# A change to a kernel

A Trainium2 kernel in Tile. Each change is traced through the code before it is run; then its result is given, and at the end why.

## The inputs

From the reference program:

~~~python
kernel_name = 'mk_prb_d2_jaxref_r4_6b225a'
~~~

The reference program's inputs, by name, type and shape:

~~~text
L0_attn_x: float32 [2, 2048, 256]
L0_attn_c_attn_w: float32 [256, 768]
L0_attn_c_attn_b: float32 [768]
L0_attn_c_proj_w: float32 [256, 256]
L0_attn_c_proj_b: float32 [256]
L0_ffn_ln_g: float32 [256]
L0_ffn_ln_b: float32 [256]
L0_ffn_abel_w: float32 [256, 256]
L0_ffn_abel_b: float32 [256]
L0_ffn_gate_w_moe: float32 [256, 8]
L0_ffn_gate_b_moe: float32 [8]
L0_ffn_w1: float32 [8, 256, 1024]
L0_ffn_b1: float32 [8, 1024]
L0_ffn_w2: float32 [8, 1024, 256]
L0_ffn_b2: float32 [8, 256]
L0_ffn_gens: float32 [3, 256, 256]
L0_ffn_mix_w: float32 [512, 1]
L0_ffn_mix_b: float32 [1]
L1_attn_in_proj_w: float32 [1024, 256]
L1_attn_conv_w: float32 [512, 1, 4]
L1_attn_conv_b: float32 [512]
L1_attn_x_proj_w: float32 [48, 512]
L1_attn_dt_proj_w: float32 [512, 16]
L1_attn_dt_proj_b: float32 [512]
L1_attn_A_log: float32 [512, 16]
L1_attn_D: float32 [512]
L1_attn_out_proj_w: float32 [256, 512]
L1_ffn_weight: float32 [256, 256]
L1_ffn_alpha: float32 [1]
L1_ffn_bias: float32 [256]
~~~

## The kernel

This version passes the check below. Parts that the changes do not touch are left out, as marked.

~~~python
from contextlib import ExitStack
import numpy as np
import concourse.bass as bass
import concourse.tile as tile
from concourse import mybir
from concourse.masks import make_identity
from concourse._compat import with_exitstack
F32 = mybir.dt.float32
AF = mybir.ActivationFunctionType
ALU = mybir.AluOpType
AX = mybir.AxisListType
PSUM = bass.MemoryType.PSUM
DRAM = bass.MemoryType.DRAM
P = 128
B = 2
S = 2048
D = 256
NT = B * S // P
TPB = S // P
CH = 512
H = 16
HS = 16
NG = 4
E = 8
# ... lines 25 to 27 left out
NB = DI // P
# ... lines 29 to 32 left out
BIG = 3.0e38
TERMS = 15
THETA = 2.0
SQUARINGS = 18
# ... lines 37 to 39 left out
def _place(table, sizes):
    at = 0
    for name, n in sizes:
        table[name] = (at, at + n)
        at += n
    return at
NCOLS = _place(
    _COLS,
    [
        ("bq", NG),
        ("bk", NG),
# ... lines 51 to 60 left out
NROWS = _place(
    _ROWS,
    [
        ("bv", D),
# ... lines 65 to 69 left out
        ("bias", D),
        ("abel_b", D),
        ("thr", SQUARINGS),
# ... lines 73 to 76 left out
def tile_model(ctx: ExitStack, tc: tile.TileContext, t, out):
    nc = tc.nc
    const = ctx.enter_context(tc.tile_pool(name="const", bufs=1))
# ... lines 80 to 83 left out
    def col(name):
        a, z = _COLS[name]
        return cols[:, a:z]
    def row(name):
        a, z = _ROWS[name]
        return rows[:, a:z]
    ident = const.tile([P, P], F32, name="ident")
    make_identity(nc, ident)
    ones = const.tile([P, P], F32, name="ones")
    nc.gpsimd.memset(ones, 1.0)
    xa = const.tile([P, NT, D], F32, name="xa")
    rot = const.tile([P, 2, D], F32, name="rot")
    def rstd_of(pool, mv, n, name):
        r = pool.tile([P, n], F32, tag="rstd", name=name)
        nc.vector.tensor_scalar(r, mv[:, :, 1], EPS, None, ALU.add)
        nc.scalar.activation(r, r, AF.Sqrt)
        nc.vector.reciprocal(r, r)
        return r
    def stats_of(pool, src, n, name):
        st = pool.tile([P, n, 6], F32, tag="st", name=f"st_{name}")
        mv = pool.tile([P, n, 2], F32, tag="mv", name=f"mv_{name}")
        for i in range(n):
            nc.vector.bn_stats(st[:, i, :], src[:, i, :])
            nc.vector.bn_aggr(mv[:, i, :], st[:, i, :])
        return mv
    def normalised(pool, src, mv, r, n, tag, name):
        y = pool.tile([P, n, D], F32, tag=tag, name=name)
        for i in range(n):
            nc.vector.tensor_scalar(
                y[:, i, :], src[:, i, :], mv[:, i, 0:1], r[:, i : i + 1], ALU.subtract, ALU.mult
            )
        return y
    x_tiles = t["x"].rearrange("(n p) d -> p n d", p=P)
# ... lines 117 to 124 stand in the diff
                name="pa_ps", bufs=4, space=PSUM
            ) as pa_ps:
                for c in range(NCH):
                    xg = xa[:, c * QT : (c + 1) * QT, :]
                    nc.sync.dma_start(xg, x_tiles[:, c * QT : (c + 1) * QT, :])
                for c in range(NCH):
                    xg = xa[:, c * QT : (c + 1) * QT, :]
                    mv = stats_of(pa, xg, QT, f"a{c}")
                    r = rstd_of(pa, mv, QT, f"ra{c}")
                    n1 = normalised(pa, xg, mv, r, QT, "n1", f"n1_{c}")
                    mv2 = stats_of(pa, n1, QT, f"b{c}")
                    r2 = rstd_of(pa, mv2, QT, f"rb{c}")
                    n2 = normalised(pa, n1, mv2, r2, QT, "n2", f"n2_{c}")
                    for k in range(2):
                        p1 = pa_ps.tile([P, CH], F32, tag="tr", name=f"p1_{c}_{k}")
                        p2 = pa_ps.tile([P, CH], F32, tag="tr", name=f"p2_{c}_{k}")
                        for i in range(QT):
                            ds = slice(k * P, (k + 1) * P)
                            nc.tensor.transpose(p1[:, i * P : (i + 1) * P], n1[:, i, ds], ident)
# ... lines 144 to 163 stand in the diff
    eye = pool.tile([P, 2, D], F32, tag="eye", bufs=1, name="eye")
    nc.gpsimd.memset(eye, 0.0)
    for k in range(2):
        nc.gpsimd.tensor_copy(eye[:, k, k * P : (k + 1) * P], ident)
    def product(lt, r, name):
        ps = ps_pool.tile([P, 2, D], F32, tag="misc", name=name)
        for m in range(2):
            for k in range(2):
                nc.tensor.matmul(
                    ps[:, m, :],
                    lhsT=lt[:, k, m * P : (m + 1) * P],
                    rhs=r[:, k, :],
                    start=(k == 0),
                    stop=(k == 1),
                )
        return ps
    def transposed(r, tag, bufs, name):
        ps = ps_pool.tile([P, 2, D], F32, tag="misc", name=f"{name}_ps")
        for m in range(2):
            for k in range(2):
                nc.tensor.transpose(
                    ps[:, k, m * P : (m + 1) * P], r[:, m, k * P : (k + 1) * P], ident
                )
        rt = pool.tile([P, 2, D], F32, tag=tag, bufs=bufs, name=name)
        nc.scalar.copy(rt, ps)
        return rt
    left = None
    for g in range(3):
        a = pool.tile([P, 2, D], F32, tag="ga", bufs=1, name=f"ga{g}")
        nc.sync.dma_start(a, t["gens"][g])
        at = pool.tile([P, 2, D], F32, tag="gat", bufs=1, name=f"gat{g}")
        nc.sync.dma_start(at, t["gens_t"][g])
        ab = pool.tile([P, 2, D], F32, tag="r", bufs=2, name=f"ab{g}")
        nc.scalar.activation(ab, a, AF.Abs)
        ps = ps_pool.tile([P, 2, D], F32, tag="misc", name=f"nrm{g}")
        for k in range(2):
            nc.tensor.matmul(ps[:, 0, :], lhsT=ones, rhs=ab[:, k, :], start=(k == 0), stop=(k == 1))
        norm = pool.tile([P, 1], F32, tag="norm", bufs=1, name=f"norm{g}")
        nc.vector.tensor_reduce(norm, ps[:, 0, :], AX.X, ALU.max)
        yield
        on = pool.tile([P, SQUARINGS], F32, tag="on", bufs=1, name=f"on{g}")
        nc.vector.tensor_scalar(on, row("thr"), norm, None, ALU.is_lt)
        off = pool.tile([P, SQUARINGS], F32, tag="off", bufs=1, name=f"off{g}")
        nc.vector.tensor_scalar(off, on, -0.5, 1.0, ALU.mult, ALU.add)
        down = pool.tile([P, SQUARINGS], F32, tag="down", bufs=1, name=f"down{g}")
        nc.vector.tensor_tensor_scan(down, off, off, 1.0, ALU.mult, ALU.bypass)
        scale = down[:, SQUARINGS - 1 : SQUARINGS]
        nc.vector.tensor_scalar(off, on, -1.0, 1.0, ALU.mult, ALU.add)
        fine = pool.tile([P, 2], F32, tag="fine", bufs=1, name=f"fine{g}")
        nc.vector.tensor_scalar(fine[:, 0:1], norm, NAN_NORM, None, ALU.is_lt)
        nc.vector.reciprocal(fine[:, 1:2], fine[:, 0:1])
        nc.vector.tensor_tensor(fine[:, 0:1], fine[:, 0:1], fine[:, 1:2], ALU.mult)
        nc.vector.tensor_tensor(on[:, 0:1], on[:, 0:1], fine[:, 0:1], ALU.mult)
        nc.vector.tensor_tensor(off[:, 0:1], off[:, 0:1], fine[:, 0:1], ALU.mult)
        yield
        nc.vector.tensor_scalar(at, at, scale, None, ALU.mult)
        nc.vector.tensor_scalar(a, a, scale, 1.0 / TERMS, ALU.mult, ALU.mult)
        r = pool.tile([P, 2, D], F32, tag="r", bufs=2, name=f"r{g}")
        nc.vector.tensor_tensor(r, a, eye, ALU.add)
        yield
        for k in range(TERMS - 1, 0, -1):
            ps = product(at, r, f"h{g}_{k}")
            r = pool.tile([P, 2, D], F32, tag="r", bufs=2, name=f"r{g}_{k}")
            nc.vector.scalar_tensor_tensor(r, ps, 1.0 / k, eye, ALU.mult, ALU.add)
            yield
        rt = transposed(r, "rt", 1, f"rt{g}")
        yield
        for i in range(SQUARINGS):
            j = SQUARINGS - 1 - i
            ps = product(rt, r, f"q{g}_{i}")
            keep = pool.tile([P, 2, D], F32, tag="ga", bufs=1, name=f"keep{g}_{i}")
            nc.scalar.activation(keep, r, AF.Copy, scale=off[:, j : j + 1])
            r = pool.tile([P, 2, D], F32, tag="r", bufs=2, name=f"r{g}_q{i}")
            nc.vector.scalar_tensor_tensor(r, ps, on[:, j : j + 1], keep, ALU.mult, ALU.add)
            yield
            if i < SQUARINGS - 1:
                rt = transposed(r, "rt", 1, f"rt{g}_{i}")
                yield
        if g == 0:
            left = transposed(r, "left", 1, "left0")
        elif g == 1:
            ps = product(r, left, "left1_ps")
            left = pool.tile([P, 2, D], F32, tag="left", bufs=1, name="left1")
            nc.scalar.copy(left, ps)
        else:
            ps = product(left, r, "rot_ps")
            nc.scalar.copy(rot, ps)
        yield
def attention(tc, t, col, row, ident, ones, xn1T, xa, rot):
# ... lines 253 to 454 stand in the diff
    QT = CH // P
    with ExitStack() as ctx:
        mp = ctx.enter_context(tc.tile_pool(name="mo", bufs=1))
        moeT = mp.tile([P, 2, B * S], F32, name="moeT")
        aw = mp.tile([P, 2, D], F32, name="aw")
        nc.sync.dma_start(aw, t["abel_w"])
        with ExitStack() as c1:
            gp = c1.enter_context(tc.tile_pool(name="mo_g", bufs=1))
            wp = c1.enter_context(tc.tile_pool(name="mo_w", bufs=2))
            hp = c1.enter_context(tc.tile_pool(name="mo_h", bufs=2))
            ps_h = c1.enter_context(tc.tile_pool(name="mo_ph", bufs=3, space=PSUM))
            ps_o = c1.enter_context(tc.tile_pool(name="mo_po", bufs=3, space=PSUM))
            ps_m = c1.enter_context(tc.tile_pool(name="mo_pm", bufs=2, space=PSUM))
            gw = gp.tile([P, 2, E], F32, name="gw")
            nc.sync.dma_start(gw, t["gate_w"])
            b2 = gp.tile([E, D], F32, name="b2")
            nc.sync.dma_start(b2, t["b2"])
            ps = ps_m.tile([P, NT, E], F32, tag="misc", name="lg_ps")
            for n in range(NT):
                for k in range(2):
                    nc.tensor.matmul(
                        ps[:, n, :],
                        lhsT=xn2T[:, k, n * P : (n + 1) * P],
                        rhs=gw[:, k, :],
                        start=(k == 0),
                        stop=(k == 1),
                    )
            full = [P, NT, E]
            lg = gp.tile(full, F32, name="lg")
            nc.vector.tensor_tensor(lg, ps, row("gate_b").unsqueeze(1).to_broadcast(full), ALU.add)
            iota = row("iota").unsqueeze(1).to_broadcast(full)
            late = gp.tile([P, E], F32, name="late")
            nc.vector.tensor_scalar(late, row("iota"), float(E), None, ALU.add)
            late = late.unsqueeze(1).to_broadcast(full)
            tmp = gp.tile(full, F32, name="tmp")
            best, picks = [], []
            for i in range(2):
                m = gp.tile([P, NT], F32, name=f"best{i}")
                nc.vector.tensor_reduce(m, lg, AX.X, ALU.max)
                nc.vector.tensor_tensor(
                    tmp, lg, m.unsqueeze(2).to_broadcast(full), ALU.is_equal
                )
                nc.vector.tensor_scalar(tmp, tmp, -float(E), None, ALU.mult)
                nc.vector.tensor_tensor(tmp, tmp, late, ALU.add)
                at = gp.tile([P, NT], F32, name=f"at{i}")
                nc.vector.tensor_reduce(at, tmp, AX.X, ALU.min)
                pick = gp.tile(full, F32, name=f"pick{i}")
                nc.vector.tensor_tensor(
                    pick, iota, at.unsqueeze(2).to_broadcast(full), ALU.is_equal
                )
                best.append(m)
                picks.append(pick)
                if i == 0:
                    nc.vector.tensor_scalar(tmp, pick, -BIG, None, ALU.mult)
                    nc.vector.tensor_tensor(lg, lg, tmp, ALU.add)
            w2nd = gp.tile([P, NT], F32, name="w2nd")
            nc.vector.tensor_tensor(w2nd, best[1], best[0], ALU.subtract)
            nc.scalar.activation(w2nd, w2nd, AF.Exp)
            w1st = gp.tile([P, NT], F32, name="w1st")
            nc.vector.tensor_scalar(w1st, w2nd, 1.0, None, ALU.add)
            nc.vector.reciprocal(w1st, w1st)
            nc.vector.tensor_tensor(w2nd, w2nd, w1st, ALU.mult)
            for pick, wt in zip(picks, (w1st, w2nd)):
                nc.vector.tensor_tensor(pick, pick, wt.unsqueeze(2).to_broadcast(full), ALU.mult)
            nc.vector.tensor_tensor(lg, picks[0], picks[1], ALU.add)
            wT = gp.tile([E, B * S], F32, name="wT")
            for c in range(NCH):
                ps = ps_m.tile([E, CH], F32, tag="misc", name=f"wT_{c}")
                for i in range(QT):
                    nc.tensor.transpose(ps[:, i * P : (i + 1) * P], lg[:, c * QT + i, :], ident)
# ... lines 525 to 527 left out
            nc.gpsimd.affine_select(
                out=one,
                in_=one,
                pattern=[[-1, E], [0, P]],
                compare_op=ALU.not_equal,
                fill=1.0,
                base=0,
                channel_multiplier=1,
            )
            for e in range(E):
# ... lines 538 to 541 left out
                for c in range(NCH):
                    cs = slice(c * CH, (c + 1) * CH)
                    hT = hp.tile([P, NF, CH], F32, tag="hT", name=f"hT_{e}_{c}")
                    for f in range(NF):
                        ph = ps_h.tile([P, CH], F32, tag="h", name=f"h_{e}_{c}_{f}")
                        for k in range(2):
                            nc.tensor.matmul(
                                ph,
                                lhsT=w1[:, k, f * P : (f + 1) * P],
                                rhs=xn2T[:, k, cs],
# ... lines 552 to 554 left out
                        nc.scalar.activation(
                            hT[:, f, :], ph, AF.Gelu, bias=col("b1")[:, e * NF + f : e * NF + f + 1]
                        )
                    pw = ps_m.tile([P, CH], F32, tag="misc", name=f"w_{e}_{c}")
                    nc.tensor.matmul(pw, lhsT=one[:, e, :], rhs=wT[:, cs], start=True, stop=True)
                    wb = hp.tile([P, CH], F32, tag="wb", name=f"wb_{e}_{c}")
                    nc.scalar.copy(wb, pw)
                    for d in range(2):
                        po = ps_o.tile([P, CH], F32, tag="o", name=f"o_{e}_{c}_{d}")
                        for f in range(NF):
                            nc.tensor.matmul(
                                po,
# ... lines 567 to 572 left out
                        nc.vector.tensor_tensor(ow, po, wb, ALU.mult)
                        if e == 0:
                            pb = ps_m.tile([P, CH], F32, tag="misc", name=f"b2_{c}_{d}")
                            nc.tensor.matmul(
                                pb, lhsT=b2[:, d * P : (d + 1) * P], rhs=wT[:, cs], start=True, stop=True
                            )
                            nc.vector.tensor_tensor(moeT[:, d, cs], ow, pb, ALU.add)
                        else:
                            nc.vector.tensor_tensor(moeT[:, d, cs], moeT[:, d, cs], ow, ALU.add)
        with ExitStack() as c2:
            fp = c2.enter_context(tc.tile_pool(name="mo_f", bufs=2))
            ps_f = c2.enter_context(tc.tile_pool(name="mo_pf", bufs=6, space=PSUM))
            W = 4
            for n0 in range(0, NT, W):
                both = fp.tile([P, W, 2, D], F32, tag="both", name=f"both_{n0}")
                for c in range(W // 2):
                    pa = ps_f.tile([P, 2, D], F32, tag="f", name=f"pa_{n0}_{c}")
                    pn = ps_f.tile([P, 2, D], F32, tag="f", name=f"pn_{n0}_{c}")
                    for i in range(2):
                        at = (n0 + 2 * c + i) * P
                        for k in range(2):
                            nc.tensor.matmul(
                                pa[:, i, :],
                                lhsT=xn2T[:, k, at : at + P],
# ... lines 597 to 600 left out
                        nc.tensor.matmul(
                            pa[:, i, :], lhsT=ones[0:1, :], rhs=row("abel_b")[0:1, :], start=False, stop=True
                        )
                        for k in range(2):
                            nc.tensor.matmul(
                                pn[:, i, :],
                                lhsT=moeT[:, k, at : at + P],
                                rhs=rot[:, k, :],
# ... lines 609 to 611 left out
                    nc.scalar.activation(both[:, 2 * c : 2 * c + 2, 0, :], pa, AF.Gelu)
                    nc.vector.tensor_copy(both[:, 2 * c : 2 * c + 2, 1, :], pn)
                mixed = fp.tile([P, W, 2 * D], F32, tag="mixed", name=f"mixed_{n0}")
                nc.vector.tensor_tensor(
                    mixed,
                    both.rearrange("p w s d -> p w (s d)"),
                    row("mix_w").unsqueeze(1).to_broadcast([P, W, 2 * D]),
                    ALU.mult,
                )
                g = fp.tile([P, W], F32, tag="g", name=f"g_{n0}")
                nc.vector.tensor_reduce(g, mixed, AX.X, ALU.add)
                nc.scalar.activation(g, g, AF.Sigmoid, bias=row("mix_b"))
                diff = fp.tile([P, W, D], F32, tag="diff", name=f"diff_{n0}")
                nc.gpsimd.tensor_tensor(diff, both[:, :, 1, :], both[:, :, 0, :], ALU.subtract)
                nc.vector.tensor_tensor(diff, diff, g.unsqueeze(2).to_broadcast([P, W, D]), ALU.mult)
                nc.gpsimd.tensor_tensor(diff, diff, both[:, :, 0, :], ALU.add)
                nc.vector.tensor_tensor(xa[:, n0 : n0 + W, :], xa[:, n0 : n0 + W, :], diff, ALU.add)
def state_space(tc, t, col, row, ident, ones, xa, out_tiles, stats_of, rstd_of):
    nc = tc.nc
    NC = S // CH
    QT = CH // P
    NPER = 2
    with ExitStack() as ctx:
        w = ctx.enter_context(tc.tile_pool(name="ss_w", bufs=1))
        one = ctx.enter_context(tc.tile_pool(name="ss_1", bufs=1))
        two = ctx.enter_context(tc.tile_pool(name="ss_2", bufs=2))
        bcp = ctx.enter_context(tc.tile_pool(name="ss_bc", bufs=2))
        wk = ctx.enter_context(tc.tile_pool(name="ss_k", bufs=5))
        dr = ctx.enter_context(tc.tile_pool(name="ss_d", bufs=2, space=DRAM))
        ps_y = ctx.enter_context(tc.tile_pool(name="ss_py", bufs=1, space=PSUM))
        ps_m = ctx.enter_context(tc.tile_pool(name="ss_pm", bufs=4, space=PSUM))
# ... lines 643 to 651 left out
        nc.scalar.activation(a_neg, col("a_log"), AF.Exp)
        nc.vector.tensor_scalar(a_neg, a_neg, -1.0, None, ALU.mult)
        wt = w.tile([P, 2, D], F32, name="wt")
        nc.sync.dma_start(wt, t["weight"])
        tern = w.tile([P, 2, D], F32, name="tern")
        nc.scalar.activation(tern, wt, AF.Abs)
        part = w.tile([P, 1], F32, name="part")
        nc.vector.tensor_reduce(part, tern, AX.XY, ALU.add)
        ps = ps_m.tile([P, 1], F32, tag="mm", name="absum")
        nc.tensor.matmul(ps, lhsT=ones, rhs=part, start=True, stop=True)
        lim = w.tile([P, 2], F32, name="lim")
        nc.vector.tensor_scalar(lim[:, 0:1], ps, 1.0 / (D * D), 0.7, ALU.mult, ALU.mult)
        nc.vector.tensor_scalar(lim[:, 1:2], lim[:, 0:1], -1.0, None, ALU.mult)
        nc.vector.tensor_scalar(tern, wt, lim[:, 0:1], None, ALU.is_gt)
        nc.vector.tensor_scalar(wt, wt, lim[:, 1:2], None, ALU.is_lt)
        nc.vector.tensor_tensor(tern, tern, wt, ALU.subtract)
        nc.vector.tensor_scalar(tern, tern, row("alpha"), None, ALU.mult)
        mvs, rs = [], []
        for c in range(NT // QT):
            mv = w.tile([P, QT, 2], F32, name=f"mv3_{c}")
            st = one.tile([P, QT, 6], F32, tag="st", bufs=2, name=f"st3_{c}")
            xg = xa[:, c * QT : (c + 1) * QT, :]
            for i in range(QT):
                nc.vector.bn_stats(st[:, i, :], xg[:, i, :])
                nc.vector.bn_aggr(mv[:, i, :], st[:, i, :])
            r = w.tile([P, QT], F32, name=f"r3_{c}")
            nc.vector.tensor_scalar(r, mv[:, :, 1], EPS, None, ALU.add)
            nc.scalar.activation(r, r, AF.Sqrt)
            nc.vector.reciprocal(r, r)
            mvs.append(mv)
            rs.append(r)
        carry, tail = [], []
        for b in range(B):
            cr = w.tile([P, DS, NB], F32, name=f"carry{b}")
            nc.gpsimd.memset(cr, 0.0)
            carry.append(cr)
            tl = w.tile([P, NB, DC - 1], F32, name=f"tail{b}")
            nc.gpsimd.memset(tl, 0.0)
            tail.append(tl)
        def work(name):
            return wk.tile([P, NB, CH], F32, tag="wk", name=name)
        for c in range(NC):
            for b in range(B):
                u = f"{b}_{c}"
                g = b * NC + c
                n0 = g * QT
                xg = xa[:, n0 : n0 + QT, :]
                n3 = one.tile([P, QT, D], F32, tag="n3", name=f"n3_{u}")
                for i in range(QT):
                    nc.vector.tensor_scalar(
# ... lines 702 to 706 left out
                        ALU.mult,
                    )
                nc.gpsimd.tensor_tensor(
                    xg, xg, row("bias").unsqueeze(1).to_broadcast([P, QT, D]), ALU.add
                )
                xnT = two.tile([P, 2, CH], F32, tag="xnT", name=f"xnT_{u}")
                for k in range(2):
                    ps = ps_m.tile([P, CH], F32, tag="mm", name=f"tr_{u}_{k}")
                    for i in range(QT):
                        nc.tensor.transpose(
                            ps[:, i * P : (i + 1) * P], n3[:, i, k * P : (k + 1) * P], ident
                        )
                    nc.scalar.copy(xnT[:, k, :], ps)
# ... lines 720 to 722 left out
                for m in range(2 * NB):
                    ps = ps_m.tile([P, CH], F32, tag="mm", name=f"in_{u}_{m}")
# ... lines 725 to 732 left out
                    if m < NB:
                        nc.scalar.copy(xr[:, m, DC - 1 :], ps)
# ... lines 735 to 737 left out
                for m in range(NB):
                    cw = col("conv_w")[:, m * DC : (m + 1) * DC]
                    nc.vector.tensor_scalar(
# ... lines 741 to 743 left out
                        col("conv_b")[:, m : m + 1],
                        ALU.mult,
                        ALU.add,
                    )
                    for k in range(1, DC):
                        nc.vector.scalar_tensor_tensor(
                            cv[:, m, :], xr[:, m, k : k + CH], cw[:, k : k + 1], cv[:, m, :], ALU.mult, ALU.add
# ... lines 751 to 754 left out
                ps = ps_m.tile([DR + 2 * DS, CH], F32, tag="mm", name=f"xp_{u}")
# ... lines 756 to 764 left out
                for m in range(NB):
                    ps = ps_m.tile([P, CH], F32, tag="mm", name=f"dt_{u}_{m}")
# ... lines 767 to 769 left out
                    nc.scalar.activation(
                        dt[:, m, :], ps, AF.Identity, bias=col("dt_b")[:, m : m + 1]
                    )
                s1, s2 = work(f"s1_{u}"), work(f"s2_{u}")
                nc.vector.scalar_tensor_tensor(s1, dt, -1.0, dt, ALU.mult, ALU.max)
                nc.scalar.activation(s1, s1, AF.Exp, scale=-1.0)
                nc.vector.tensor_scalar(s2, s1, 1.0, None, ALU.add)
# ... lines 777 to 779 left out
                nc.vector.scalar_tensor_tensor(dt, dt, 0.0, s2, ALU.max, ALU.add)
                dx = two.tile([P, NB, CH], F32, tag="dx", name=f"dx_{u}")
                nc.gpsimd.tensor_tensor(dx, dt, xs, ALU.mult)
                y = ps_y.tile([P, NB, CH], F32, tag="y", name=f"y_{u}")
                bc = None
                for n in range(DS):
# ... lines 786 to 794 left out
                    for m in range(NB):
                        nc.scalar.activation(
                            da[:, m, :], dt[:, m, :], AF.Exp, scale=a_neg[:, m * DS + n : m * DS + n + 1]
                        )
                    nc.vector.tensor_tensor(uh, dx, bc[:, 0, i : i + 1, :].to_broadcast(full), ALU.mult)
                    hh = work(f"hh_{u}_{n}")
                    for m in range(NB):
                        nc.vector.tensor_tensor_scan(
                            hh[:, m, :], da[:, m, :], uh[:, m, :], carry[b][:, n, m : m + 1], ALU.mult, ALU.add
                        )
                    nc.scalar.copy(carry[b][:, n, :], hh[:, :, CH - 1])
                    nc.gpsimd.tensor_tensor(hh, hh, bc[:, 1, i : i + 1, :].to_broadcast(full), ALU.mult)
                    for m in range(NB):
                        nc.tensor.matmul(
                            y[:, m, :], lhsT=ident, rhs=hh[:, m, :], start=(n == 0), stop=(n == DS - 1)
# ... lines 810 to 816 left out
                for h in range(2):
                    ps = ps_m.tile([P, 2, D], F32, tag="mm", name=f"out_{u}_{h}")
                    for i in range(2):
                        at = slice((2 * h + i) * P, (2 * h + i + 1) * P)
# ... lines 821 to 840 left out
def _layout(i):
# ... lines 842 to 844 left out
    qkv, qkv_b = f["L0_attn_c_attn_w"], f["L0_attn_c_attn_b"]
# ... lines 846 to 853 left out
    bk = spread(qkv_b[None, D : 2 * D]).reshape(NG, NG, 32)
# ... lines 855 to 909 left out
~~~

## The check

Each version is built for the chip and then run in the instruction-level simulator with its race detector on. The run must end, and the outputs must be finite and agree with the reference within bounds. A version can fail by a data race, a semaphore race, a deadlock, NaN or inf, wrong values, a read of memory that it has not written, or a refusal by the build. The simulator fills memory that was never written with NaN and refuses most reads of bytes that still belong to an earlier tile. Tile gives a tile its slot at its first write; tiles of one tag take their slots in the order in which the code first writes them, while other ready work may be reordered; a deadlock over slots is found when the kernel is built.

## Change 1, to the kernel above

~~~diff
--- before.py
+++ after.py
@@ -117,8 +117,8 @@
     out_tiles = out.rearrange("(n p) d -> p n d", p=P)
     QT = CH // P
     NCH = NT // QT
-    with tc.tile_pool(name="x2", bufs=1) as x2p:
-        xn2T = x2p.tile([P, 2, B * S], F32, name="xn2T")
+    with tc.tile_pool(name="x2", bufs=1, space=DRAM) as x2p:
+        xn2_d = x2p.tile([P, 2, B * S], F32, name="xn2_d")
         with tc.tile_pool(name="x1", bufs=1) as x1p:
             xn1T = x1p.tile([P, 2, B * S], F32, name="xn1T")
             with tc.tile_pool(name="pa", bufs=2) as pa, tc.tile_pool(
@@ -144,20 +144,27 @@
                             nc.tensor.transpose(p2[:, i * P : (i + 1) * P], n2[:, i, ds], ident)
                         cs = slice(c * CH, (c + 1) * CH)
                         nc.scalar.copy(xn1T[:, k, cs], p1)
+                        x2 = pa.tile([P, CH], F32, tag="x2", name=f"x2_{c}_{k}")
                         nc.vector.tensor_scalar(
-                            xn2T[:, k, cs],
+                            x2,
                             p2,
                             col("ln_g")[:, k : k + 1],
                             col("ln_b")[:, k : k + 1],
                             ALU.mult,
                             ALU.add,
                         )
+                        nc.sync.dma_start(xn2_d[:, k, cs], x2)
                     nc.gpsimd.tensor_tensor(xg, xg, n1, ALU.add)
                     nc.gpsimd.tensor_tensor(
                         xg, xg, row("b_proj").unsqueeze(1).to_broadcast([P, QT, D]), ALU.add
                     )
             attention(tc, t, col, row, ident, ones, xn1T, xa, rot)
-        experts(tc, t, col, row, ident, ones, xn2T, xa, rot)
+        with tc.tile_pool(name="x2s", bufs=1) as x2s:
+            xn2T = x2s.tile([P, 2, B * S], F32, name="xn2T")
+            for c in range(NCH):
+                cs = slice(c * CH, (c + 1) * CH)
+                nc.sync.dma_start(xn2T[:, :, cs], xn2_d[:, :, cs])
+            experts(tc, t, col, row, ident, ones, xn2T, xa, rot)
     state_space(tc, t, col, row, ident, ones, xa, out_tiles, stats_of, rstd_of)
 def exponentials(tc, t, row, ident, ones, pool, ps_pool, rot):
     nc = tc.nc
@@ -253,202 +260,299 @@
     nc = tc.nc
     NJ = S // CH
     QT = CH // P
+    HC = CH // 2
+    BF = mybir.dt.bfloat16
     with ExitStack() as ctx:
         w = ctx.enter_context(tc.tile_pool(name="at_w", bufs=1))
-        qkv = ctx.enter_context(tc.tile_pool(name="at_qkv", bufs=2))
+        qk = ctx.enter_context(tc.tile_pool(name="at_qk", bufs=3))
+        vp = ctx.enter_context(tc.tile_pool(name="at_v", bufs=2))
         pp = ctx.enter_context(tc.tile_pool(name="at_p", bufs=3))
         sm = ctx.enter_context(tc.tile_pool(name="at_s", bufs=2))
         ex = ctx.enter_context(tc.tile_pool(name="at_e", bufs=1))
-        ps_s = ctx.enter_context(tc.tile_pool(name="at_ps", bufs=2, space=PSUM))
-        ps_v = ctx.enter_context(tc.tile_pool(name="at_pv", bufs=2, space=PSUM))
-        ps_m = ctx.enter_context(tc.tile_pool(name="at_pm", bufs=2, space=PSUM))
+        ps_s = ctx.enter_context(tc.tile_pool(name="at_ps", bufs=3, space=PSUM))
+        ps_v = ctx.enter_context(tc.tile_pool(name="at_pv", bufs=1, space=PSUM))
+        ps_m = ctx.enter_context(tc.tile_pool(name="at_pm", bufs=1, space=PSUM))
         wq = w.tile([P, 2, NG, P], F32, name="wq")
         nc.sync.dma_start(wq, t["wq"])
         wk = w.tile([P, 2, NG, P], F32, name="wk")
         nc.sync.dma_start(wk, t["wk"])
         wv = w.tile([P, 2, D], F32, name="wv")
         nc.sync.dma_start(wv, t["wv"])
-        wo = w.tile([P, NG, D], F32, name="wo")
-        nc.sync.dma_start(wo, t["w_proj"])
-        mask = w.tile([P, P], F32, name="mask")
-        nc.gpsimd.memset(mask, 0.0)
-        nc.gpsimd.affine_select(
-            out=mask,
-            in_=mask,
-            pattern=[[-1, P]],
-            compare_op=ALU.is_ge,
-            fill=-BIG / 10,
-            base=0,
-            channel_multiplier=1,
-        )
-        sums = w.tile([P, NG, 32], F32, name="sums")
-        nc.gpsimd.memset(sums, 0.0)
-        nc.gpsimd.affine_select(
-            out=sums,
-            in_=sums,
-            pattern=[[-32, NG], [0, 32]],
-            compare_op=ALU.not_equal,
-            fill=1.0,
-            base=-HS,
-            channel_multiplier=1,
-        )
+        wo = w.tile([P, 2, D], F32, name="wo")
+        for g in range(NG):
+            for j in range(NG):
+                r0 = (g % 2) * NG * HS + j * HS
+                nc.scalar.dma_start(
+                    wo[r0 : r0 + HS, g // 2, :], t["w_proj"][32 * j : 32 * j + HS, g, :]
+                )
+        identb = w.tile([P, P], BF, name="identb")
+        nc.gpsimd.tensor_copy(identb, ident)
+        masks = []
+        for step, name in ((1, "mask_qk"), (-1, "mask_kq")):
+            mask = w.tile([P, P], BF, name=name)
+            nc.gpsimd.memset(mask, 0.0)
+            nc.gpsimd.affine_select(
+                out=mask,
+                in_=mask,
+                pattern=[[-step, P]],
+                compare_op=ALU.is_ge,
+                fill=-BIG / 10,
+                base=0,
+                channel_multiplier=step,
+            )
+            masks.append(mask)
+        zeros = w.tile([P, P], BF, name="zeros")
+        nc.gpsimd.memset(zeros, 0.0)
         places = []
         for i in range(2):
             pl = w.tile([P, QT, NG, 32], F32, name=f"place{i}")
             nc.gpsimd.memset(pl, 0.0)
             places.append(pl)
-        background = exponentials(tc, t, row, ident, ones, ex, ps_m, rot)
-        n_steps = 3 * (4 + TERMS - 1 + 2 * SQUARINGS)
-        per_unit = -(-n_steps // (B * NG * NJ))
         def project(b, g):
-            qT = qkv.tile([P, S], F32, tag="qT", name=f"qT_{b}_{g}")
-            kT = qkv.tile([P, S], F32, tag="kT", name=f"kT_{b}_{g}")
-            v = qkv.tile([P, TPB, NG, 32], F32, tag="v", name=f"v_{b}_{g}")
+            u = f"{b}_{g}"
+            qT = qk.tile([P, S], F32, tag="qT", name=f"qT_{u}")
+            kT = qk.tile([P, S], F32, tag="kT", name=f"kT_{u}")
+            made = {"qT": qT, "kT": kT}
+            def steps():
+                for c in range(NJ // 2):
+                    for dst, wt, bias in ((qT, wq, "bq"), (kT, wk, "bk")):
+                        ps = ps_s.tile([P, 2, CH], F32, tag="sc", name=f"{bias}_{u}_{c}")
+                        for h in range(2):
+                            at = b * S + (2 * c + h) * CH
+                            for k in range(2):
+                                nc.tensor.matmul(
+                                    ps[:, h, :],
+                                    lhsT=wt[:, k, g, :],
+                                    rhs=xn1T[:, k, at : at + CH],
+                                    start=(k == 0),
+                                    stop=(k == 1),
+                                )
+                        nc.scalar.activation(
+                            dst[:, 2 * c * CH : (2 * c + 2) * CH],
+                            ps.rearrange("p h c -> p (h c)"),
+                            AF.Identity,
+                            bias=col(bias)[:, g : g + 1],
+                        )
+                        yield
+            return made, steps()
+        def project_v(b, g, made):
+            u = f"{b}_{g}"
+            v = made["v"] = vp.tile([P, TPB, NG, 32], F32, tag="v", name=f"v_{u}")
             nc.gpsimd.memset(v[:, :, :, HS:32], 1.0)
-            for c in range(NJ):
-                for dst, wt, bias in ((qT, wq, "bq"), (kT, wk, "bk")):
-                    ps = ps_m.tile([P, CH], F32, tag="misc", name=f"{bias}_{b}_{g}_{c}")
+            GW = NG * HS
+            ps = ps_s.tile([P, TPB, GW], F32, tag="sc", name=f"vps_{u}")
+            for i in range(TPB):
+                at = b * S + i * P
+                for k in range(2):
+                    nc.tensor.matmul(
+                        ps[:, i],
+                        lhsT=xn1T[:, k, at : at + P],
+                        rhs=wv[:, k, g * GW : (g + 1) * GW],
+                        start=(k == 0),
+                        stop=(k == 1),
+                    )
+            bv = row("bv")[:, g * GW : (g + 1) * GW].rearrange("p (j i) -> p j i", i=HS)
+            for j in range(NG):
+                nc.vector.tensor_tensor(
+                    v[:, :, j, 0:HS],
+                    ps[:, :, j * HS : (j + 1) * HS],
+                    bv[:, j : j + 1, :].to_broadcast([P, TPB, HS]),
+                    ALU.add,
+                )
+        def maxima(b, g, made):
+            qT, kT = made["qT"], made["kT"]
+            for j in range(NJ):
+                u = f"{b}_{g}_{j}"
+                best = sm.tile([P, QT, NG, NJ], F32, tag="best", name=f"best_{u}")
+                for i in range(QT):
+                    qs = slice(j * CH + i * P, j * CH + (i + 1) * P)
+                    for c in range(j + 1):
+                        n = CH if c < j else (i + 1) * P
+                        for pr in range(2):
+                            ps = ps_s.tile([P, 2, CH], F32, tag="sc", name=f"m_{u}_{i}_{c}_{pr}")
+                            for h in range(2):
+                                r0 = 32 * (2 * pr + h)
+                                nc.tensor.matmul(
+                                    ps[:, h, 0:n],
+                                    lhsT=qT[r0 : r0 + 32, qs],
+                                    rhs=kT[r0 : r0 + 32, c * CH : c * CH + n],
+                                    start=True,
+                                    stop=(c < j),
+                                )
+                            if c == j:
+                                for h in range(2):
+                                    nc.tensor.matmul(
+                                        ps[:, h, n - P : n],
+                                        lhsT=identb,
+                                        rhs=masks[0],
+                                        start=False,
+                                        stop=True,
+                                    )
+                            nc.vector.tensor_reduce(
+                                best[:, i, 2 * pr : 2 * pr + 2, c], ps[:, :, 0:n], AX.X, ALU.max
+                            )
+                            if (i, c, pr) == (QT - 1, j, 1):
+                                pl = places[j % 2]
+                                nc.vector.tensor_reduce(
+                                    pl[:, :, :, HS], best[:, :, :, 0 : j + 1], AX.X, ALU.max, negate=True
+                                )
+                                pt = ps_m.tile([P, CH], F32, tag="misc", name=f"mt_{u}")
+                                for q in range(QT):
+                                    nc.tensor.transpose(
+                                        pt[:, q * P : (q + 1) * P],
+                                        pl[:, q].rearrange("p j i -> p (j i)"),
+                                        ident,
+                                    )
+                                js = slice(j * CH, (j + 1) * CH)
+                                nc.vector.tensor_tensor(qT[:, js], qT[:, js], pt, ALU.add)
+                            yield
+        def attend(b, g, made, attn):
+            qT, kT, v = made["qT"], made["kT"], made["v"]
+            def values(j, kb, pr, off, pt, pv):
+                for h in range(2):
+                    for f in range(2):
+                        lo, hi = max(off, f * HC), (f + 1) * HC
+                        if lo < hi:
+                            r0 = 32 * (2 * h + f)
+                            nc.tensor.matmul(
+                                pv[r0 : r0 + 32, pr, lo - f * HC : HC],
+                                lhsT=v[:, kb, 2 * pr + h, :],
+                                rhs=pt[:, h, lo:hi],
+                                start=False,
+                                stop=(pr == 0 and kb == (QT * j + 1 if f == 0 else QT * j + 3)),
+                                tile_position=(0, r0),
+                            )
+            def finish(j, pv):
+                u = f"{b}_{g}_{j}"
+                raw = sm.tile([P, 2, HC], F32, tag="raw", bufs=1, name=f"raw_{u}")
+                nc.scalar.copy(raw, pv)
+                tr = ps_m.tile([P, 2, 2, 2, 2, 32], F32, tag="misc", name=f"tr_{u}")
+                for pr in range(2):
                     for k in range(2):
-                        nc.tensor.matmul(
-                            ps,
-                            lhsT=wt[:, k, g, :],
-                            rhs=xn1T[:, k, b * S + c * CH : b * S + (c + 1) * CH],
-                            start=(k == 0),
-                            stop=(k == 1),
-                        )
-                    nc.scalar.activation(
-                        dst[:, c * CH : (c + 1) * CH],
-                        ps,
-                        AF.Identity,
-                        bias=col(bias)[:, g : g + 1],
-                    )
-            GW = NG * HS
-            bv = row("bv")[:, g * GW : (g + 1) * GW].rearrange("p (j i) -> p j i", i=HS)
-            for c in range(2):
-                n = TPB // 2
-                ps = ps_m.tile([P, n, NG, HS], F32, tag="misc", name=f"vps_{b}_{g}_{c}")
-                for i in range(n):
-                    at = b * S + (c * n + i) * P
-                    for k in range(2):
-                        nc.tensor.matmul(
-                            ps[:, i],
-                            lhsT=xn1T[:, k, at : at + P],
-                            rhs=wv[:, k, g * GW : (g + 1) * GW],
-                            start=(k == 0),
-                            stop=(k == 1),
-                        )
-                for j in range(NG):
-                    nc.vector.tensor_tensor(
-                        v[:, c * n : (c + 1) * n, j, 0:HS],
-                        ps[:, :, j, :],
-                        bv[:, j : j + 1, :].to_broadcast([P, n, HS]),
-                        ALU.add,
-                    )
-            return qT, kT, v
-        def maxima(b, g, j, qT, kT):
-            best = sm.tile([P, QT, NG, NJ], F32, tag="best", name=f"best_{b}_{g}_{j}")
-            for i in range(QT):
-                qs = slice(j * CH + i * P, j * CH + (i + 1) * P)
-                for c in range(j + 1):
-                    n = CH if c < j else (i + 1) * P
-                    for pr in range(2):
-                        ps = ps_s.tile([P, 2, CH], F32, tag="sc", name=f"m_{b}_{g}_{j}_{i}_{c}_{pr}")
+                        nc.tensor.transpose(
+                            tr[:, pr, k].rearrange("p h f i -> p (h f i)"),
+                            raw[:, pr, k * P : (k + 1) * P],
+                            ident,
+                        )
+                inv = sm.tile([P, 2, 2, 2, 2], F32, tag="inv", name=f"inv_{u}")
+                nc.vector.reciprocal(inv, tr[:, :, :, :, :, HS])
+                for pr in range(2):
+                    for f in range(2):
+                        n0 = 2 * f
+                        c0 = (g * NG + 2 * pr) * HS
+                        nc.vector.tensor_tensor(
+                            attn[j][:, n0 : n0 + 2, c0 : c0 + 2 * HS].rearrange("p k (h i) -> p k h i", i=HS),
+                            tr[:, pr, :, :, f, 0:HS],
+                            inv[:, pr, :, :, f].unsqueeze(3).to_broadcast([P, 2, 2, HS]),
+                            ALU.mult,
+                        )
+            late = None
+            for j in range(NJ):
+                if g == 0:
+                    attn[j] = vp.tile([P, QT, D], F32, tag="attn", bufs=5, name=f"attn_{b}_{j}")
+                pv = ps_v.tile([P, 2, HC], F32, tag="pv", name=f"pv_{b}_{g}_{j}")
+                nc.tensor.matmul(
+                    pv.rearrange("p a (b c) -> p (a b) c", c=P),
+                    lhsT=zeros,
+                    rhs=zeros.unsqueeze(1).to_broadcast([P, QT, P]),
+                    start=True,
+                    stop=False,
+                )
+                for kb in range(QT * (j + 1)):
+                    off = max(0, kb - QT * j) * P
+                    for pr in (1, 0):
+                        ps = ps_s.tile([P, 2, CH], F32, tag="sc", name=f"s_{b}_{g}_{j}_{kb}_{pr}")
+                        pt = pp.tile([P, 2, CH], F32, tag="pt", name=f"p_{b}_{g}_{j}_{kb}_{pr}")
                         for h in range(2):
                             r0 = 32 * (2 * pr + h)
                             nc.tensor.matmul(
-                                ps[:, h, 0:n],
-                                lhsT=qT[r0 : r0 + 32, qs],
-                                rhs=kT[r0 : r0 + 32, c * CH : c * CH + n],
+                                ps[:, h, off:CH],
+                                lhsT=kT[r0 : r0 + 32, kb * P : (kb + 1) * P],
+                                rhs=qT[r0 : r0 + 32, j * CH + off : (j + 1) * CH],
                                 start=True,
-                                stop=True,
+                                stop=(kb < QT * j),
                             )
-                        if c == j:
-                            dg = ps[:, :, n - P : n]
-                            nc.vector.tensor_tensor(
-                                dg, dg, mask.unsqueeze(1).to_broadcast([P, 2, P]), ALU.add
-                            )
-                        nc.vector.tensor_reduce(
-                            best[:, i, 2 * pr : 2 * pr + 2, c], ps[:, :, 0:n], AX.X, ALU.max
-                        )
-            pl = places[j % 2]
-            nc.vector.tensor_reduce(
-                pl[:, :, :, HS], best[:, :, :, 0 : j + 1], AX.X, ALU.max, negate=True
-            )
-            ps = ps_m.tile([P, CH], F32, tag="misc", name=f"mt_{b}_{g}_{j}")
-            for i in range(QT):
-                nc.tensor.transpose(
-                    ps[:, i * P : (i + 1) * P], pl[:, i].rearrange("p j i -> p (j i)"), ident
-                )
-            qs = slice(j * CH, (j + 1) * CH)
-            nc.vector.tensor_tensor(qT[:, qs], qT[:, qs], ps, ALU.add)
-        def attend(b, g, j, qT, kT, v):
-            pv = ps_v.tile([P, CH], F32, tag="pv", name=f"pv_{b}_{g}_{j}")
-            last = QT * (j + 1) - 1
-            for kb in range(last + 1):
-                off = max(0, kb - QT * j) * P
-                for pr in range(2):
-                    ps = ps_s.tile([P, 2, CH], F32, tag="sc", name=f"s_{b}_{g}_{j}_{kb}_{pr}")
-                    pt = pp.tile([P, 2, CH], F32, tag="pt", name=f"p_{b}_{g}_{j}_{kb}_{pr}")
-                    for h in range(2):
-                        r0 = 32 * (2 * pr + h)
-                        nc.tensor.matmul(
-                            ps[:, h, off:CH],
-                            lhsT=kT[r0 : r0 + 32, kb * P : (kb + 1) * P],
-                            rhs=qT[r0 : r0 + 32, j * CH + off : (j + 1) * CH],
-                            start=True,
-                            stop=True,
-                        )
-                    nc.scalar.activation(
-                        pt[:, :, off:CH], ps[:, :, off:CH], AF.Exp, scale=float(HS) ** -0.5
+                        if kb >= QT * j:
+                            for h in range(2):
+                                nc.tensor.matmul(
+                                    ps[:, h, off : off + P],
+                                    lhsT=identb,
+                                    rhs=masks[1],
+                                    start=False,
+                                    stop=True,
+                                )
+                        nc.scalar.activation(
+                            pt[:, :, off:CH], ps[:, :, off:CH], AF.Exp, scale=float(HS) ** -0.5
+                        )
+                        if late is not None:
+                            late()
+                        late = lambda a=(j, kb, pr, off, pt, pv): values(*a)
+                        yield
+                late()
+                late = None
+                finish(j, pv)
+                if g == NG - 1:
+                    done.append(output(b, j, attn[j]))
+        def output(b, j, attn):
+            aT = sm.tile([P, 2, CH], F32, tag="aT", bufs=1, name=f"aT_{b}_{j}")
+            for k in range(2):
+                ps = ps_m.tile([P, CH], F32, tag="misc", name=f"aTp_{b}_{j}_{k}")
+                for i in range(QT):
+                    nc.tensor.transpose(
+                        ps[:, i * P : (i + 1) * P], attn[:, i, k * P : (k + 1) * P], ident
                     )
-                    if kb >= QT * j:
-                        dg = pt[:, :, off : off + P]
-                        nc.gpsimd.affine_select(
-                            out=dg,
-                            in_=dg,
-                            pattern=[[0, 2], [1, P]],
-                            compare_op=ALU.is_ge,
-                            fill=0.0,
-                            base=0,
-                            channel_multiplier=-1,
-                        )
-                    for h in range(2):
-                        hj = 2 * pr + h
-                        nc.tensor.matmul(
-                            pv[32 * hj : 32 * hj + 32, off:CH],
-                            lhsT=v[:, kb, hj, :],
-                            rhs=pt[:, h, off:CH],
-                            start=(kb == 0),
-                            stop=(kb == last),
-                        )
-            raw = sm.tile([P, CH], F32, tag="raw", name=f"raw_{b}_{g}_{j}")
-            nc.vector.tensor_copy(raw, pv)
-            den = ps_m.tile([P, CH], F32, tag="misc", name=f"den_{b}_{g}_{j}")
-            nc.tensor.matmul(
-                den, lhsT=sums.rearrange("p j i -> p (j i)"), rhs=raw, start=True, stop=True
-            )
-            inv = sm.tile([P, CH], F32, tag="inv", name=f"inv_{b}_{g}_{j}")
-            nc.vector.reciprocal(inv, den)
-            nc.vector.tensor_tensor(raw, raw, inv, ALU.mult)
+                nc.scalar.copy(aT[:, k, :], ps)
+                yield
             for c in range(2):
-                po = ps_m.tile([P, 2, D], F32, tag="misc", name=f"po_{b}_{g}_{j}_{c}")
+                po = ps_m.tile([P, 2, D], F32, tag="misc", name=f"po_{b}_{j}_{c}")
                 for i in range(2):
                     at = (2 * c + i) * P
-                    nc.tensor.matmul(
-                        po[:, i, :], lhsT=raw[:, at : at + P], rhs=wo[:, g, :], start=True, stop=True
-                    )
+                    for k in range(2):
+                        nc.tensor.matmul(
+                            po[:, i, :],
+                            lhsT=aT[:, k, at : at + P],
+                            rhs=wo[:, k, :],
+                            start=(k == 0),
+                            stop=(k == 1),
+                        )
                 n0 = b * TPB + j * QT + 2 * c
                 nc.vector.tensor_tensor(xa[:, n0 : n0 + 2, :], xa[:, n0 : n0 + 2, :], po, ALU.add)
-        for b in range(B):
-            for g in range(NG):
-                qT, kT, v = project(b, g)
-                for j in range(NJ):
-                    maxima(b, g, j, qT, kT)
-                    attend(b, g, j, qT, kT, v)
-                    for _ in range(per_unit):
-                        next(background, None)
-        for _ in background:
+                yield
+        groups = [(b, g) for b in range(B) for g in range(NG)]
+        rotate = exponentials(tc, t, row, ident, ones, ex, ps_m, rot)
+        n_units = 2 * QT * NJ * (NJ + 1) // 2
+        rot_every = len(groups) * n_units // (3 * (5 + TERMS - 1 + 2 * SQUARINGS))
+        made, attn, done = {}, {}, []
+        made[0], steps = project(*groups[0])
+        for _ in steps:
             pass
+        tick = 0
+        for s in range(len(groups) + 1):
+            ahead, first, second = iter(()), iter(()), iter(())
+            if s + 1 < len(groups):
+                made[s + 1], ahead = project(*groups[s + 1])
+            if s < len(groups):
+                first = maxima(*groups[s], made[s])
+            if s > 0:
+                second = attend(*groups[s - 1], made[s - 1], attn)
+            if s < len(groups):
+                project_v(*groups[s], made[s])
+            for i in range(n_units):
+                next(first, None)
+                next(second, None)
+                if i % (n_units // 6) == n_units // 12:
+                    next(ahead, None)
+                tick += 1
+                if tick % rot_every == 0:
+                    next(rotate, None)
+                elif done and tick % rot_every == 1 and next(done[0], done) is done:
+                    done.pop(0)
+            for x in (first, second, ahead):
+                for _ in x:
+                    pass
+        for x in (*done, rotate):
+            for _ in x:
+                pass
 def experts(tc, t, col, row, ident, ones, xn2T, xa, rot):
     nc = tc.nc
     NCH = B * S // CH
~~~

### Trace

1. Hunks in order.
 - `xn2T` becomes a DRAM tile `xn2_d`.
 - The first phase writes a staging tile `x2` (pool `pa`, two slots) and DMAs it out; after attention a new SBUF `xn2T` is loaded from it.
 - Attention pools: `at_qk` has 3 slots, `at_v` 2 (tag `attn` 5), `at_ps` 3, `at_pv` 1, `at_pm` 1.
 - `wo` is packed to `[P, 2, D]` by 16 small DMAs; `identb`, `masks`, `zeros` are bf16.
 - `project`, `maxima`, `attend`, `output` are interleaved as generators.
 - `pv` changes to `[P, 2, HC]` with a zeroing matmul and column tiles.

2. PSUM: `sc` is 2*512*4 = 4 KiB, two banks, times 3 gives 6; `pv` adds 1 and `misc` 1. Eight of eight, and `pa_ps` is closed by then. It fits.

3. SBUF, in bytes for what changed.
 - Old: `xn2T` 32768, `wo` 4096, `mask` and `sums` 1024, q/k/v 49152, `best` 512, `raw` 4096, `inv` 4096: 95744.
 - New: `wo` 2048, bf16 tiles 4*256 = 1024, q/k 49152, `v` 16384, `attn` 20480, `best` 512, `raw` 2048, `inv` 128, `aT` 4096: 95872.
 - Growth is 128 bytes.
 - The rest: `xa` and `xn1T` 65536, `rot`, `ident`, `ones` 3072, `wq`, `wk`, `wv`, places 14336, `pt` 12288, `ex` about 14688. With 95872 that is 205792.
 - `rows` and `cols` have left-out entries; the names used suggest about 7000 bytes, so about 212.8 thousand against the roughly 208 KiB that the Trainium skill's SBUF page leaves. Tight, with a remainder that cannot be fixed exactly. Open risk, no demonstrated overflow.

4. Who writes `xn2T`? `nc.sync.dma_start(xn2_d[:, k, cs], x2)` covers k = 0, 1 and c = 0..7, hence all columns. The load reads `xn2_d[:, :, cs]` for the same eight ranges. Both pass through a tile, so the read is ordered after the writes by tracked accesses.

5. `wo` packing: channel g*64 + j*16 + i must sit at block g//2, row (g%2)*64 + j*16 + i. For g=3, j=3: r0 = 64+48 = 112, block 1, source rows 96..111. That matches the channel order in `attn`, c0 = (g*NG + 2*pr)*HS. All 128 rows of both blocks are written.

6. Masks: step 1 keeps p - f >= 0, query on partitions, as `maxima` needs. Step -1 keeps f - p >= 0, key on partitions, as `attend` needs. The fill -3e37 is finite in bf16, and 0 times it is 0. Through `identb` it adds to scores already written with `start=True` in that bank, whose bits are set. Exp of it is 0. Each h has its own 2 KiB bank. Could the 32-row score matmul and the 128-row mask matmul collide in that bank? The second uses every row group, the first's included, and the Trainium skill's TensorE page has matmuls start and complete in program order; the PSUM page's collision measurement concerns different row tiles of one tiling mode. No collision follows from these lines.

7. `pv`: the zeroing matmul writes 4*128 = 512 columns on 128 partitions with `start=True`, so all bits are set and all data is 0. Later writes use `start=False` on partitions r0..r0+31, hence accumulate. Does a second `start` clear a neighbour? None follows until the next `pv` tile, whose slot waits for `nc.scalar.copy(raw, pv)`. Column ranges of `pv` at j=0: kb=0 gives f=0 0..255 and f=1 0..255; kb=1, off=128, gives f=0 128..255; kb=2, off=256, skips f=0; kb=3, off=384, gives f=1 columns 128..255. `stop` falls on kb=1 for f=0 and kb=3 for f=1, with pr=0 traced last. The last matmul of each quadrant thus carries it. The PSUM page says that flag has no observable effect on hardware.

8. `finish`: after transposing, free index (h, f, i) comes from partition 32*(2h+f)+i, and the query is f*256 + k*128 + p. Target blocks n0 = 2f, k = 0, 1 and columns c0 + h*16 + i agree. `inv` reads column HS, the ones column from the `v` memset, positive at the causal maximum. One PSUM input per vector operation.

9. Generator counts: `maxima` 2*4*(1+2+3+4) = 80 units, `attend` 8+16+24+32 = 80, `n_units` = 80. `ahead` has four steps and is called at i = 6, 19, 32, 45, 58, 71; leftovers are drained. At pass s, q/k of s+1, s, s-1 are live: three slots. `v` of s and s-1: two slots. The max addition to `qT` for j=3 is traced before the 80th yield, so `attend` in the next pass sees it.

10. Is `attn` with five slots a deadlock? `rot_every` = 640 // 165 = 3, so an output step is traced every third tick, five calls each, about 15 ticks. At s=4, finishes are at i = 8, 24, 48 and in the drain; outputs 0..2 are traced before the pass ends. At s=5, `attn_1_0` takes the fifth slot at i=8; `attn_1_1` at i=24 needs `attn_0_0`, read at s=4. `attn_1_2` and `attn_1_3` likewise need tiles read earlier. The output of (0,3) is traced in the first ticks of s=5. No reader stands behind its waiter.

11. `misc` with one slot: `mt`, `tr`, `aTp`, `po`, `nrm`, `product` and `transposed` each trace their last reader before any other `misc` tile is written, since no yield falls between. `pt` with three slots: `late` holds one tile back, leaving two. `aT` with one slot: only `done[0]` advances, so outputs never overlap. These close.

12. `project_v`: 16 groups of 64 columns, 8 per bank, each finished before the next start; the reads come after. `late` binds its arguments as defaults. `rotate` is drained before `experts` reads `rot`.

13. Weighing: no ordering, indexing or slot fault was met. The riskiest new access is the `start=False` accumulation in `pv`, closed by the zeroing matmul with `start=True` over the bank. What remains is the tight SBUF total, up 128 bytes on a passing version. The forecast is a pass, with a build refusal next.

Verdict before the run: it passes the check (chance of passing: 77 in 100).

### Result

The version passed the check. It also gave the right result on a Trainium2 chip.

## Why change 1 passed

A near version deadlocked:

~~~text
DeadlockException: Deadlock detected!
Tile attn_1_1_7650 (needed by I-7949, InstTensorTensor from kernel.py::441) is waiting for a slot of tag 'attn' of pool 'at_v' (bufs=5); all of that tag's slots are held by attn_0_0_1460, attn_0_1_1641, attn_0_2_1942, attn_0_3_2378, attn_1_0_7471.
Tile rt2_7_ps_7974 (needed by I-7975, InstMatmult from kernel.py::191) is waiting for a slot of tag 'misc' of pool 'at_pm' (bufs=1); all of that tag's slots are held by tr_1_0_1_7942.
Tile pv_1_1_0_8983 (needed by I-8984, InstMemset from kernel.py::452) is waiting for a slot of tag 'pv' of pool 'at_pv' (bufs=1); all of that tag's slots are held by pv_1_0_3_8390.
[cut]
~~~

From that version to this one:

~~~diff
--- before.py
+++ after.py
@@ -302,4 +302,6 @@
             )
             masks.append(mask)
+        zeros = w.tile([P, P], BF, name="zeros")
+        nc.gpsimd.memset(zeros, 0.0)
         places = []
         for i in range(2):
@@ -418,5 +420,5 @@
                                 rhs=pt[:, h, lo:hi],
                                 start=False,
-                                stop=(kb == (QT * j + 1 if f == 0 else QT * j + 3)),
+                                stop=(pr == 0 and kb == (QT * j + 1 if f == 0 else QT * j + 3)),
                                 tile_position=(0, r0),
                             )
@@ -450,5 +452,11 @@
                     attn[j] = vp.tile([P, QT, D], F32, tag="attn", bufs=5, name=f"attn_{b}_{j}")
                 pv = ps_v.tile([P, 2, HC], F32, tag="pv", name=f"pv_{b}_{g}_{j}")
-                nc.vector.memset(pv, 0.0)
+                nc.tensor.matmul(
+                    pv.rearrange("p a (b c) -> p (a b) c", c=P),
+                    lhsT=zeros,
+                    rhs=zeros.unsqueeze(1).to_broadcast([P, QT, P]),
+                    start=True,
+                    stop=False,
+                )
                 for kb in range(QT * (j + 1)):
                     off = max(0, kb - QT * j) * P
@@ -538,7 +546,6 @@
                 if tick % rot_every == 0:
                     next(rotate, None)
-                elif done and tick % 3 == 0:
-                    if next(done[0], done) is done:
-                        done.pop(0)
+                elif done and tick % rot_every == 1 and next(done[0], done) is done:
+                    done.pop(0)
             for x in (first, second, ahead):
                 for _ in x:
~~~

The riskiest place is the five-slot tag `attn`, since each tile is freed only after `output` is traced. `rot_every` is 640 // 165 = 3. The fixed branch, `elif done and tick % rot_every == 1`, advances `done[0]` on ticks that the `rotate` branch does not take. At s=4 the first three outputs of batch 0 finish, and the fourth is traced early in s=5, so `attn_1_1` finds the slot of `attn_0_0` free.

The near version wrote `elif done and tick % 3 == 0` under `if tick % rot_every == 0`. With `rot_every` = 3 both conditions are the same, so the `elif` could never run, even once `rotate` was exhausted. Every output then waited for the final `for x in (*done, rotate)`, behind all later writes of `attn`. The message agrees: `attn_1_1_7650` waits while `attn_0_0` to `attn_0_3` and `attn_1_0` hold all five slots. The waits on `misc` and `pv` are likely consequences: `tr_1_0_1_7942` is read by the same blocked work.

The deciding rule comes from the code and the message: a slot's last reader must not be traced behind the write that needs the slot, where that reader itself waits for that write or for work blocked behind it. The near version never became a program, so its other differences were not run there.

The trace in hindsight. The forecast was right. Step 10 decided it: `rot_every` 3, five calls per output, about 15 ticks, finishes at i = 8, 24, 48 and in the drain; each recounts correctly. The byte sums of step 3 (95744, 95872, 205792) and the unit counts of step 9 (80, 80) also recount. Step 3's figure of about 7000 bytes for `rows` and `cols` rested on left-out lines; the result settles that the kernel fits. Step 13 named the `pv` accumulation as riskiest, while the near version's failure points to the slots that step 10 had closed.

To carry over. When a change defers readers of slot-limited tiles into generators advanced by tick counters, compute the counter constants and check that each branch can run, and that the reader is traced before the write that needs its slot.
